# A change to a kernel

A Trainium2 kernel in raw Bass. Each change is traced through the code before it is run; then its result is given, and at the end why.

## The inputs

From the reference program:

~~~python
kernel_name = 'mk_decoder_postln_d2_seqx_r8_69ee01'
~~~

The reference program's inputs, by name, type and shape:

~~~text
x: float32 [32, 128, 128]
ctx_1024: float32 [32, 128, 128]
L0_attn_ln1_g: float32 [128]
L0_attn_ln1_b: float32 [128]
L0_attn_Wqkv: float32 [128, 384]
L0_attn_bqkv: float32 [384]
L0_attn_Wo: float32 [128, 128]
L0_attn_bo: float32 [128]
L0_attn_ln2_g: float32 [128]
L0_attn_ln2_b: float32 [128]
L0_attn_W1: float32 [128, 512]
L0_attn_b1: float32 [512]
L0_attn_W2: float32 [512, 128]
L0_attn_b2: float32 [128]
L0_xattn_W_Q: float32 [16, 128, 8]
L0_xattn_W_K: float32 [16, 128, 8]
L0_xattn_W_V: float32 [16, 128, 8]
L0_xattn_g_w: float32 [128, 128]
L0_xattn_g_b: float32 [128]
L0_xattn_out_w: float32 [128, 128]
L0_xattn_out_b: float32 [128]
L0_ffn_norm1_w: float32 [128]
L0_ffn_norm2_w: float32 [128]
L0_ffn_wq: float32 [128, 128]
L0_ffn_wk: float32 [128, 128]
L0_ffn_wv: float32 [128, 128]
L0_ffn_wo: float32 [128, 128]
L0_ffn_router_w: float32 [128, 8]
L0_ffn_sh_gate: float32 [128, 256]
L0_ffn_sh_up: float32 [128, 256]
L0_ffn_sh_down: float32 [256, 128]
L0_ffn_e_gate: float32 [8, 128, 256]
L0_ffn_e_up: float32 [8, 128, 256]
L0_ffn_e_down: float32 [8, 256, 128]
L1_attn_inW_f: float32 [512, 128]
L1_attn_convW_f: float32 [256, 1, 4]
L1_attn_convB_f: float32 [256]
L1_attn_xpW_f: float32 [40, 256]
L1_attn_dtW_f: float32 [256, 8]
L1_attn_dtB_f: float32 [256]
L1_attn_Alog_f: float32 [256, 16]
L1_attn_Dp_f: float32 [256]
L1_attn_outW_f: float32 [128, 256]
L1_attn_inW_b: float32 [512, 128]
L1_attn_convW_b: float32 [256, 1, 4]
L1_attn_convB_b: float32 [256]
L1_attn_xpW_b: float32 [40, 256]
L1_attn_dtW_b: float32 [256, 8]
L1_attn_dtB_b: float32 [256]
L1_attn_Alog_b: float32 [256, 16]
L1_attn_Dp_b: float32 [256]
L1_attn_outW_b: float32 [128, 256]
L1_xattn_W_Q: float32 [128, 128]
L1_xattn_W_K: float32 [128, 128]
L1_xattn_W_V: float32 [128, 128]
L1_xattn_W_O: float32 [128, 128]
L1_ffn_w_gate: float32 [384, 128]
L1_ffn_w_up: float32 [384, 128]
L1_ffn_w_down: float32 [128, 384]
~~~

## The kernel

This version passes the check below. Parts that the changes do not touch are left out, as marked.

~~~python
from contextlib import ExitStack
import numpy as np
import concourse.bass as bass
from concourse import mybir
ALU = mybir.AluOpType
ACT = mybir.ActivationFunctionType
F32 = mybir.dt.float32
BF16 = mybir.dt.bfloat16
U32 = mybir.dt.uint32
AX_X = mybir.AxisListType.X
B, T, D = 32, 128, 128
G = 4
NG = B // G
GT = G * T
BANK = 512
H, HD = 16, D // 16
QUAD = 32
NJ = T // QUAD
NK = H // NJ
# ... lines 20 to 30 left out
    def sb(self, name, shape, dt=F32):
        return self.stack.enter_context(self.nc.sbuf_tensor(f"{self.stage}_{name}", shape, dt))
    def ps(self, name, shape, dt=F32):
        return self.stack.enter_context(self.nc.psum_tensor(f"{self.stage}_{name}", shape, dt))
    def sem(self, name):
        semaphore = self.nc.alloc_semaphore(f"{self.stage}_{name}")
        COUNTED.append(semaphore)
        return semaphore
class Steps:
    def __init__(self, engine, sem, base=0, per_loop=0):
        self.engine, self.sem, self.base, self.n, self.per_loop = engine, sem, base, 0, per_loop
    def then(self, instruction):
        instruction.then_inc(self.sem, 1)
        self.n += 1
    def settle(self):
        self.engine.wait_ge(self.sem, self.base + self.n)
    def settle_apart(self, passed):
        self.settle()
        self.engine.sem_inc(passed, 1)
    def closed(self):
        assert self.n == self.per_loop, f"the loop's body has {self.n} steps"
# ... lines 52 to 54 left out
    steps.then(nc.vector.scalar_tensor_tensor(out=left, in0=out, scalar=-(q + 1.0), in1=largest, op0=ALU.mult, op1=ALU.add))
# ... lines 56 to 58 left out
    steps.then(nc.vector.scalar_tensor_tensor(out=out, in0=left, scalar=1.0 / q, in1=out, op0=ALU.mult, op1=ALU.add))
# ... lines 60 to 68 left out
def bn(ap, *dims):
    return bass.AP(ap.tensor, ap.offset, [ap.ap[0]] + [list(d) for d in dims])
def spread(ap, n):
    return bass.AP(ap.tensor, ap.offset, list(ap.ap) + [[0, n]])
def repeat(ap, n):
    return bass.AP(ap.tensor, ap.offset, [ap.ap[0], [0, n]] + list(ap.ap[1:]))
# ... lines 75 to 100 left out
    def root(self, nc, pool, c, n):
        pool.wait_ge(self.var_ready, n + 1)
        nc.gpsimd.tensor_tensor(self.rstd[:], self.var[:], c.minus_half[:], ALU.pow).then_inc(self.rstd_ready, 1)
    def apply(self, nc, dve, x, out, n, done):
        dve.wait_ge(self.rstd_ready, n + 1)
        for b in range(G):
            r = self.rstd[:, b:b + 1]
            if self.rms:
                nc.vector.tensor_scalar(out(b), x[:, b, :], r, None, ALU.mult).then_inc(done, 1)
            else:
                nc.vector.tensor_scalar(out(b), x[:, b, :], self.moments[:, b, 0:1], r, ALU.subtract, ALU.mult).then_inc(done, 1)
class Parts:
    SLOTS = 8
    ROWS = 7 * HD
    STEPS = 4
    HALF = 64
# ... lines 117 to 123 left out
        self.qT = m.sb("qT", [T, 2, H // 2, T], BF16)
        self.kT = m.sb("kT", [T, 2, H // 2, T], BF16)
# ... lines 126 to 162 left out
def all_steps(engine, before, step, after=2):
# ... lines 164 to 170 left out
def attention(nc, stage, x_all, y_all, c, p, rope):
    PAIRS, HALF, NS, SLOTS, RING = H // 2, 64, 3, 6, 3
    with ExitStack() as stack:
        m = Mem(nc, stack, stage)
        NP = 4 if rope else 2
        w_qk = m.sb("w_qk", [D, NP, D])
        w_v = m.sb("w_v", [D, D])
        w_o = m.sb("w_o", [D, D])
        gain = m.sb("gain", [D, 2])
        before = Norm(m, "before", rms=not rope)
# ... lines 181 to 187 left out
        v_wide = m.sb("v_wide", [T, 2, G, H, QUAD])
        top = m.sb("top", [T, 2, 2, PAIRS])
# ... lines 190 to 195 left out
        inv = m.sb("inv", [T, H])
        att = m.sb("att", [T, 2 * G, D])
        attT = m.sb("attT", [D, GT])
# ... lines 199 to 208 left out
        ps_s = m.ps("ps_s", [T, 2, NJ, T])
        ps_e = m.ps("ps_e", [T, 2, NJ, T])
        ps_o = m.ps("ps_o", [128, BANK])
        ps_u = m.ps("ps_u", [T, BANK])
        ps_r = m.ps("ps_r", [128, 2, BANK])
        loaded = m.sem("loaded")
# ... lines 215 to 217 left out
        filled = [m.sem(f"filled{bank}") for bank in range(2)]
        taken = [m.sem(f"taken{bank}") for bank in range(2)]
# ... lines 220 to 237 left out
        inv_ready = m.sem("inv_ready")
        att_ready = m.sem("att_ready")
        y_done = m.sem("y_done")
        dve_steps = m.sem("dve_steps")
        block = stack.enter_context(nc.Block())
        LAG_E, LAG_V, LAG_U, LAG_O, LEAD = 4, 5, 6, 2, 2
        FIRST, LAST = -LEAD * G, B + 2 * G
# ... lines 245 to 316 left out
        ALL_LOADED = 16 * p["n_loads"]
        @block.tensor
        def _(pe):
            def fill(key, emit):
                bank, n = AT[key]
                if n > 0:
                    pe.wait_ge(taken[bank], n)
                emit(ps_r[:, bank, :]).then_inc(filled[bank], 1)
            def turn_x(n):
                pe.wait_ge(xn_ready, (n + 1) * G)
                def emit(dst):
                    for b in range(G):
                        last = nc.tensor.transpose(dst[:, b * T:(b + 1) * T], xn[:, b, :], c.ident[:])
                    return last
                fill(("x", n), emit)
            def project(name, n, which):
                if which == 0:
                    bank, at = AT[("x", n)]
                    pe.wait_ge(taken[bank], at + 1)
                    if n == 0:
                        pe.wait_ge(loaded, ALL_LOADED)
                fill((name, n), lambda dst: nc.tensor.matmul(dst, w_qk[:, which, :], xnT[:, n % RING, :], start=True, stop=True))
            def values_in(n):
                def emit(dst):
                    for b in range(G):
                        last = nc.tensor.matmul(dst[:, b * D:(b + 1) * D], xnT[:, n % RING, b * T:(b + 1) * T], w_v[:], start=(b == 0), stop=(b == G - 1), skip_group_check=True)
                    return last
                fill(("v", n), emit)
# ... lines 345 to 382 left out
            def values(b):
# ... lines 384 to 409 left out
            def turn_att(n):
                pe.wait_ge(att_ready, (n + 1) * G)
                def emit(dst):
                    for b in range(G):
                        last = nc.tensor.transpose(dst[:, b * T:(b + 1) * T], att[:, n % 2 * G + b, :], c.ident[:])
                    return last
                fill(("a", n), emit)
            def output(n):
                bank, at = AT[("a", n)]
                pe.wait_ge(taken[bank], at + 1)
                def emit(dst):
                    for b in range(G):
                        last = nc.tensor.matmul(dst[:, b * D:(b + 1) * D], attT[:, b * T:(b + 1) * T], w_o[:], start=(b == 0), stop=(b == G - 1), skip_group_check=True)
                    return last
                fill(("o", n), emit)
# ... lines 425 to 590 left out
        def _(dve):
# ... lines 592 to 638 left out
            def add_x(n):
                bank, at = AT[("o", n)]
                dve.wait_ge(filled[bank], at + 1)
                rows = slice(n * G, (n + 1) * G)
                nc.vector.tensor_tensor(y_all[:, rows, :], ps_r[:, bank, :].rearrange("p (g d) -> p g d", g=G), x_all[:, rows, :], ALU.add).then_inc(taken[bank], 1)
# ... lines 644 to 674 left out
U = 2
def gelu_ffn(nc, stage, x_all, y_all, c, p):
    F = 4 * D
    KF = F // 128
    with ExitStack() as stack:
# ... lines 680 to 685 left out
        before = [Norm(m, f"before{u}") for u in range(U)]
        after = [Norm(m, f"after{u}") for u in range(U)]
# ... lines 688 to 691 left out
        total = m.sb("total", [T, U, G, D])
        ps_a = m.ps("ps_a", [D, U, GT])
        ps_h = m.ps("ps_h", [128, 4, GT])
        ps_y = m.ps("ps_y", [T, U, G, D])
        loaded = m.sem("loaded")
# ... lines 697 to 703 left out
        total_ready = m.sem("total_ready")
        x_ready = m.sem("x_ready")
        dve_steps = m.sem("dve_steps")
        pool_steps = m.sem("pool_steps")
        block = stack.enter_context(nc.Block())
        ALL_LOADED = 16 * 6
# ... lines 710 to 721 left out
        def _(pe):
            pe.wait_ge(loaded, ALL_LOADED)
            def turn(i):
                for u in range(U):
                    for b in range(G):
                        pe.wait_ge(yn_ready, (i * U + u) * G + b + 1)
                        last = nc.tensor.transpose(ps_a[:, u, b * T:(b + 1) * T], yn[:, u, b, :], c.ident[:])
                    last.then_inc(yn_turned, 1)
# ... lines 730 to 750 left out
        def _(act):
            act.wait_ge(loaded, ALL_LOADED)
            def copy_turned(i):
                for u in range(U):
                    act.wait_ge(yn_turned, i * U + u + 1)
                    nc.scalar.activation(ynT[:, u, :], ps_a[:, u, :], ACT.Identity, bias=gain[:, 1:2], scale=gain[:, 0:1]).then_inc(ynT_ready, 1)
# ... lines 757 to 785 left out
        def _(dve):
# ... lines 787 to 807 left out
            HALF = 2 * U * G
# ... lines 809 to 814 left out
def retention(nc, stage, x_all, ctx_dram, c, p):
    with ExitStack() as stack:
# ... lines 817 to 819 left out
        w_o = m.sb("w_o", [D, D])
# ... lines 821 to 825 left out
        xg = m.sb("xg", [T, G, D])
        ctx = m.sb("ctx", [T, G, D])
# ... lines 828 to 831 left out
        v_wide = m.sb("v_wide", [T, G, H, D])
# ... lines 833 to 843 left out
        after = Norm(m, "after")
        ps_s = m.ps("ps_s", [T, NJ, NK, T])
        ps_t = m.ps("ps_t", [T, 2, BANK])
        ps_a = m.ps("ps_a", [T, BANK])
        ps_o = m.ps("ps_o", [T, 3, D])
        loaded = m.sem("loaded")
        arrived = [m.sem(f"arrived{b}") for b in range(G)]
        padded = m.sem("padded")
# ... lines 852 to 860 left out
        scores_ready = m.sem("scores_ready")
# ... lines 862 to 871 left out
        x_ready = m.sem("x_ready")
        dve_steps = m.sem("dve_steps")
        pool_steps = m.sem("pool_steps")
        block = stack.enter_context(nc.Block())
        LOADS = ((w_qg[:, 0:D], p["w_q"]), (w_qg[:, D:2 * D], p["w_g"]), (w_kv[:, 0:D], p["w_k"]), (w_kv[:, D:2 * D], p["w_v"]),
                 (w_o[:], p["w_o"]), (b_g[:], all_rows(p["b_g"])), (b_o[:], all_rows(p["b_o"])),
                 (cos[:], p["cos"]), (sin[:], p["sin"]), (decay[:], p["decay"]))
        ALL_LOADED = 16 * len(LOADS)
# ... lines 880 to 899 left out
        def _(pe):
            pe.wait_ge(loaded, ALL_LOADED)
            def scores(i, b):
                pe.wait_ge(turn_taken, (i * G + b) * 2 + 2)
                if exists(i, b - 1):
                    pe.wait_ge(sim_ready, (i * G + b) * NJ)
                for two in range(NJ // 2):
                    for k in range(NK):
                        for j in (2 * two, 2 * two + 1):
                            r = slice(j % 2 * parts.HALF, j % 2 * parts.HALF + parts.ROWS)
                            pair = 2 * k + two
                            last = nc.tensor.matmul(ps_s[:, j, k, :], parts.kT[r, b % 2, pair, :], parts.qT[r, b % 2, pair, :],
                                                    start=(k == 0), stop=(k == NK - 1), skip_group_check=True)
                            if k == NK - 1:
                                last.then_inc(scores_ready, 1)
# ... lines 915 to 923 left out
            def values(i, b):
                for j in range(NJ):
                    pe.wait_ge(sim_ready, (i * G + b) * NJ + j + 1)
                    for k in range(NK):
                        h = head_at(j, k)
                        r = slice(k * QUAD, (k + 1) * QUAD)
                        last = nc.tensor.matmul(ps_o[r, 0, :], v_wide[:, b % G, h, r], sim[:, b % 2, j, k, :],
                                                start=(j == 0), stop=(j == NJ - 1), skip_group_check=True)
                last.then_inc(pv_ready, 1)
# ... lines 933 to 1018 left out
        def _(dve):
# ... lines 1020 to 1095 left out
            peeled, per_loop = steps.n, p["dve_steps"]
# ... lines 1097 to 1107 left out
def moe(nc, stage, x_all, y_all, c, p):
    E, F = 8, 256
    KF = F // 128
    ORDER = [E] + list(range(E))
    with ExitStack() as stack:
# ... lines 1113 to 1119 left out
        before = Norm(m, "before", rms=True)
        after = Norm(m, "after")
# ... lines 1122 to 1128 left out
        shifted = m.sb("shifted", [T, G, E])
# ... lines 1130 to 1134 left out
        at = m.sb("at", [T, G, 2])
# ... lines 1136 to 1149 left out
        loaded = m.sem("loaded")
# ... lines 1151 to 1165 left out
        exp_ready = m.sem("exp_ready")
# ... lines 1167 to 1169 left out
        x_ready = m.sem("x_ready")
        dve_steps = m.sem("dve_steps")
        passed = m.sem("passed")
        block = stack.enter_context(nc.Block())
        LOADS = ((w_gate[:, 0:E, :], p["e_gate"].rearrange("e d f -> d e f")), (w_gate[:, E, :], p["sh_gate"]),
# ... lines 1175 to 1178 left out
        ALL_LOADED = 16 * len(LOADS)
# ... lines 1180 to 1191 left out
        def _(pe):
            pe.wait_ge(loaded, ALL_LOADED)
            def turn(n):
                for b in range(G):
                    pe.wait_ge(yn_ready, n * G + b + 1)
                    last = nc.tensor.transpose(ps_a[:, b * T:(b + 1) * T], yn[:, b, :], c.ident[:])
                last.then_inc(yn_turned, 1)
# ... lines 1199 to 1238 left out
        def _(act):
            act.wait_ge(loaded, ALL_LOADED)
            def copy_turned(n, after_group):
                act.wait_ge(yn_turned, n + 1)
                if after_group is not None:
                    act.wait_ge(up_ready, (after_group + 1) * (NE * KF))
                nc.scalar.activation(ynT[:], ps_a[:], ACT.Copy, scale=gain[:, 0:1]).then_inc(ynT_ready, 1)
# ... lines 1246 to 1267 left out
            def group(i, more):
                at_i = bass.ds(i * G, G)
                nc.gpsimd.tensor_tensor(skip[:], x_all[:, at_i, :], y_all[:, at_i, :], ALU.add).then_inc(skip_ready, 1)
                if more:
                    before.root(nc, pool, c, i + 1)
                after.root(nc, pool, c, i)
# ... lines 1274 to 1278 left out
        def _(dve):
# ... lines 1280 to 1406 left out
            HEAD, per_loop = p["steps"]
# ... lines 1408 to 1419 left out
    def __init__(self, base, bank=0):
        self.base, self.bank, self.n = base, bank, 0
# ... lines 1422 to 1424 left out
def mamba(nc, stage, x_all, c, p):
    DT, N, R, W = 2, 16, D // 16, 4
    PAD = W - 1
    TP = T + PAD
    C2 = 2
    CH = N // C2
    S = CH * DT
    SLOTS = 4
# ... lines 1433 to 1436 left out
    with ExitStack() as stack:
# ... lines 1438 to 1448 left out
        xg = m.sb("xg", [T, G, D])
        xT = m.sb("xT", [D, 2, G, TP])
# ... lines 1451 to 1472 left out
        total = m.sb("total", [T, G, D])
        after = Norm(m, "after")
        ps_b = m.ps("ps_b", [128, 2, 2, C2, G // 2, T])
        ps_y = m.ps("ps_y", [128, 2, GT])
        ps_t = m.ps("ps_t", [128, 2, BANK])
        loaded = m.sem("loaded")
        prepared = m.sem("prepared")
        a_ready = m.sem("a_ready")
        group_in = m.sem("group_in")
        filled = m.sem("filled")
        taken = m.sem("taken")
# ... lines 1484 to 1500 left out
        total_ready = m.sem("total_ready")
        x_ready = m.sem("x_ready")
        dve_steps = m.sem("dve_steps")
        block = stack.enter_context(nc.Block())
        LOADS = []
# ... lines 1506 to 1519 left out
        ALL_LOADED = 16 * len(LOADS)
        PRO = 15
        PER = 2 * 10 + 2
        PREPARED = 5 + len(LOG1P_PAIRS) + 2 * DT
        ALL_TAKEN = 2
# ... lines 1525 to 1532 left out
        def fillings_before(d, s, more=True):
# ... lines 1534 to 1587 left out
        def _(pe):
            pe.wait_ge(loaded, ALL_LOADED)
            pe.wait_ge(prepared, PREPARED)
            def fill(f, emit):
                seq, bank = f.next()
                pe.wait_ge(taken, seq + 1)
                emit(ps_t[:, bank, :]).then_inc(filled, 1)
                return seq
            def turn_x(f, n):
                pe.wait_ge(group_in, n * 16 + 16)
                def emit(dst):
                    for b in range(G):
                        last = nc.tensor.transpose(dst[:, b * T:(b + 1) * T], xg[:, b, :], c.ident[:])
                    return last
# ... lines 1602 to 1614 left out
            def bc_dt(f, d):
                def emit(dst):
                    for t in range(DT):
                        last = nc.tensor.matmul(dst[0:R + 2 * N, :], w_bc[:, d, t, :], u[:, d, t, :], start=(t == 0), stop=(t == DT - 1))
                    return last
# ... lines 1620 to 1623 left out
            def b_columns(f, d):
                def emit(dst):
                    for at in range(G):
                        for t in range(DT):
                            for odd in range(2):
                                last = nc.tensor.matmul(dst[odd * HT:(odd + 1) * HT, at * N:(at + 1) * N], half_of(u, d, t, at, odd), w_bc[:, d, t, R:R + N],
                                                        start=(t == 0), stop=(t == DT - 1), skip_group_check=True)
                    return last
                fill(f, emit)
            def turn_du(f, d, t):
                def emit(dst):
                    for at in range(G):
                        for odd in range(2):
                            last = nc.tensor.matmul(dst[odd * HT:(odd + 1) * HT, at * 128:(at + 1) * 128], half_of(du, d, t, at, odd), c.ident[:],
                                                    start=True, stop=True, skip_group_check=True)
                    return last
# ... lines 1640 to 1670 left out
            def output(f, n, part):
# ... lines 1672 to 1767 left out
        def _(act):
# ... lines 1769 to 1773 left out
            def take(f, emit):
                seq, bank = f.next()
# ... lines 1776 to 1779 left out
            def copy_x(f):
                def emit(src):
                    src = src.rearrange("p (g t) -> p g t", g=G)
                    nc.scalar.copy(xT[:, 0, :, PAD:TP], src)
                    back = bn(src[:, 0, T - 1:T], (T, G), (-1, T))
                    return nc.scalar.copy(xT[:, 1, :, PAD:TP], back)
# ... lines 1786 to 1799 left out
            def softplus(f, steps, d, t, n):
# ... lines 1801 to 1803 left out
                if t == DT - 1:
                    act.wait_ge(taken, f.base + f.n + ALL_TAKEN)
# ... lines 1806 to 1866 left out
            steps = Steps(act, act_steps)
# ... lines 1868 to 1884 left out
        def _(pool):
            pool.memset(xT[:, :, :, 0:PAD], 0.0).then_inc(prepared, 1)
# ... lines 1887 to 1890 left out
            def spread_b(d, set_chunk):
                chunk = set_chunk % CH
                column = spread(b_col[:, d, :, chunk * C2:(chunk + 1) * C2], HT)
                one = bn(halves[:, 0:1], (0, G), (0, C2), (1, HT))
# ... lines 1895 to 1898 left out
            def group(i, more, first=False):
                for d in range(2):
                    head = d == 0 or more
                    for s in range(S):
# ... lines 1903 to 1905 left out
                        if s % DT == 0:
                            ahead = s // DT + DIAG_AHEAD
                            if ahead == CH and head:
                                pool.wait_ge(taken, taken_by(i, fillings_before(d, AT_BC + 1, more)))
# ... lines 1910 to 1916 left out
                        if s == AT_ROOT and d == 0 and not first:
                            after.root(nc, pool, c, i - 1)
            pool.wait_ge(prepared, PREPARED)
            pool.wait_ge(taken, 1 + 2 * DT + 2 + ALL_TAKEN)
# ... lines 1921 to 1927 left out
            after.root(nc, pool, c, NG - 1)
        @block.vector
        def _(dve):
            dve.wait_ge(loaded, ALL_LOADED)
            for d in range(2):
                nc.vector.tensor_tensor(w_tap[:, d, :, :], w_tap[:, d, :, :], repeat(w_in[:, d, 0:DT * 128], W), ALU.mult).then_inc(prepared, 1)
            nc.vector.tensor_tensor(halves[:], c.ident[:, 0:HT], c.ident[:, HT:T], ALU.add).then_inc(halves_made, 1)
# ... lines 1935 to 1952 left out
            def gating(d, n):
                dve.wait_ge(y_done, (n + 1) * CH)
                src = lambda t: t.rearrange("p r (g t) -> p (r g) t", g=G)
                dst = g[:, d, :, :, :].rearrange("p r g t -> p (r g) t") if d == 0 else bn(g[:, d, 0, 0, T - 1:T], (T, 2 * G), (-1, T))
                nc.vector.tensor_tensor(dst, src(ps_y[:]), src(sz[:, d, :, :]), ALU.mult).then_inc(g_ready, 1)
            def total_of(steps, n, copied):
                dve.wait_ge(taken, copied)
                nc.vector.tensor_tensor(total[:], half[:], x_all[:, bass.ds(n * G, G), :], ALU.add).then_inc(total_ready, 1)
                dve.wait_ge(total_ready, n + 1)
                after.take_moments(nc, steps, total[:])
            def finish(n):
                after.apply(nc, dve, total[:], lambda b: x_all[:, bass.ds(n * G + b, 1), :], n, x_ready)
                dve.wait_ge(x_ready, n * G + G)
            def group(i, more, steps, first=False):
                for d in range(2):
                    head = d == 0 or more
                    nd = 1 - d
                    for s in range(S):
# ... lines 1971 to 1980 left out
                            if s in AT_LOG:
                                log1p(steps, i * 2 + d + 1, s - AT_LOG[0])
                            if s == AT_LOG[-1]:
                                deltas(nd)
                        if d == 0 and not first:
                            if s == AT_TOTAL:
                                total_of(steps, i - 1, taken_by(i, fillings_before(0, AT_OUT + 1, more)))
                            if s == AT_FINISH:
                                finish(i - 1)
            HEAD = len(LOG1P_PAIRS)
            FIRST, per_loop = 2 * HEAD, 2 * HEAD + 2 * G
            steps = Steps(dve, dve_steps)
            for part in range(len(AT_LOG)):
                log1p(steps, 0, part)
            deltas(0)
            assert steps.n == HEAD
            steps = Steps(dve, dve_steps, HEAD)
            group(0, True, steps, first=True)
            assert steps.n == FIRST
            for i in range(1, NG - 1):
                steps = Steps(dve, dve_steps, i * per_loop + HEAD + FIRST - per_loop, per_loop)
                group(i, True, steps)
                steps.closed()
            steps = Steps(dve, dve_steps, (NG - 1) * per_loop + HEAD + FIRST - per_loop)
            group(NG - 1, False, steps)
            gating(1, NG * 2 - 1)
            total_of(steps, NG - 1, taken_by(NG - 1, fillings_before(1, S, False) + 1))
            finish(NG - 1)
def cross_attention(nc, stage, x_all, ctx_dram, c, p):
# ... lines 2010 to 2016 stand in the diff
        w_q = m.sb("w_q", [D, PADDED])
        w_k = m.sb("w_k", [D, PADDED])
        w_v = m.sb("w_v", [D, D])
        w_o = m.sb("w_o", [D, D])
        xg = m.sb("xg", [T, G, D])
        ctx = m.sb("ctx", [T, G, D])
        xT = m.sb("xT", [D, GT])
# ... lines 2024 to 2040 stand in the diff
        padded = m.sem("padded")
        filled = m.sem("filled")
        taken = m.sem("taken")
# ... lines 2044 to 2049 stand in the diff
        v_taken = m.sem("v_taken")
        values_ready = m.sem("values_ready")
        att_ready = m.sem("att_ready")
        out_ready = m.sem("out_ready")
        total_ready = m.sem("total_ready")
        x_ready = m.sem("x_ready")
        dve_steps = m.sem("dve_steps")
        block = stack.enter_context(nc.Block())
        LOADS = ((w_q[:, 0:D], p["w_q"]), (w_k[:, 0:D], p["w_k"]), (w_v[:], p["w_v"]), (w_o[:], p["w_o"]))
# ... lines 2059 to 2246 stand in the diff
    KF = F // 128
    PIECE = KF * GT
    RING = 4
    UP_EARLY = 5
    with ExitStack() as stack:
        m = Mem(nc, stack, stage)
        w_quant = m.sb("w_quant", [128, 3, F])
        w_T = m.sb("w_T", [128, 3, F])
        magic = m.sb("magic", [128, 2])
        amax_part = m.sb("amax_part", [128, 5])
        amax = m.sb("amax", [128, 5])
        scale = m.sb("scale", [128, 5])
        inv = m.sb("inv", [128, 5])
        inv_swish = m.sb("inv_swish", [128, 1])
        scale_both = m.sb("scale_both", [128, 1])
        amax_in = m.sb("amax_in", [128, 2, NG * KF])
        amax_left = m.sb("amax_left", [128, 2])
        amax_piece = m.sb("amax_piece", [128, 2, NG])
        xq = m.sb("xq", [T, 2, G, D])
        xqT = m.sb("xqT", [D, 2, GT])
        gate = m.sb("gate", [128, NG, KF, GT])
        up = m.sb("up", [128, NG, KF, GT])
        sig = m.sb("sig", [128, RING, PIECE])
        hidden = m.sb("hidden", [128, 2, KF, GT])
        total = m.sb("total", [T, 2, G, D])
        res = m.sb("res", [T, 2, G, D])
        after = [Norm(m, f"after{u}") for u in range(2)]
        ps_x = m.ps("ps_x", [128, 2, BANK])
        ps_f = m.ps("ps_f", [128, 2, KF, GT])
        loaded = m.sem("loaded")
# ... lines 2277 to 2300 left out
        total_ready = m.sem("total_ready")
        res_ready = m.sem("res_ready")
        stored = [m.sem(f"stored{u}") for u in range(2)]
        dve_steps = m.sem("dve_steps")
# ... lines 2305 to 2312 left out
        def _(sp):
            sp.dma_start(w_quant[:], c.w_rounded).then_inc(loaded, 16)
# ... lines 2315 to 2320 left out
        def _(pe):
            pe.wait_ge(loaded, 16)
            for n in range(3):
                for k in range(KF):
                    last = nc.tensor.transpose(ps_f[:, 0, n, k * 128:(k + 1) * 128], w_quant[:, n, k * 128:(k + 1) * 128], c.ident[:])
            last.then_inc(w_turned, 1)
            def turn_x(n):
                pe.wait_ge(xq_ready, n + 1)
                for b in range(G):
                    last = nc.tensor.transpose(ps_x[:, n % 2, b * T:(b + 1) * T], xq[:, n % 2, b, :], c.ident[:])
# ... lines 2331 to 2338 left out
            def project_down(n):
                pe.wait_ge(hidden_ready, n + 1)
                if n >= 2:
                    pe.wait_ge(total_ready, n - 1)
                for b in range(G):
                    for k in range(KF):
                        last = nc.tensor.matmul(ps_x[:, n % 2, b * D:(b + 1) * D], hidden[:, n % 2, k, b * T:(b + 1) * T], w_T[:, W_DOWN, k * 128:(k + 1) * 128],
                                                start=(b == 0 and k == 0), stop=(b == G - 1 and k == KF - 1), skip_group_check=True)
# ... lines 2347 to 2356 left out
        def _(act):
            act.wait_ge(w_turned, 1)
            nc.scalar.copy(w_T[:], ps_f[:, 0, :, 0:F]).then_inc(wT_ready, 1)
            def copy_x(n):
                act.wait_ge(xq_turned, n + 1)
                nc.scalar.copy(xqT[:, n % 2, :], ps_x[:, n % 2, :]).then_inc(xqT_ready, 1)
            def copy_ff(n):
                for w, dst in ((W_GATE, gate), (W_UP, up)):
                    for k in range(KF):
                        act.wait_ge(ff_ready, n * 2 * KF + w * KF + k + 1)
                        nc.scalar.copy(dst[:, n, k, :], ps_f[:, w, k, :]).then_inc(ff_taken, 1)
            def sigmoid(n):
# ... lines 2369 to 2374 left out
                nc.scalar.activation(s, s, ACT.Identity, bias=magic[:, 0:1], scale=65536.0).then_inc(sig_steps, 1)
                act.wait_ge(sig_steps, 2 * n + 2)
                nc.scalar.activation(s, s, ACT.Identity, bias=magic[:, 1:2]).then_inc(sig_ready, 1)
            def round_up(n):
                nc.scalar.activation(up_of(n), up_of(n), ACT.Identity, bias=magic[:, 0:1], scale=column_of(inv, A_UP)).then_inc(up_shifted, 1)
                act.wait_ge(up_shifted, n + 1)
                nc.scalar.activation(up_of(n), up_of(n), ACT.Identity, bias=magic[:, 1:2]).then_inc(up_ready, 1)
            def round_swish(n):
                nc.scalar.activation(gate_of(n), gate_of(n), ACT.Identity, bias=magic[:, 0:1], scale=inv_swish[:]).then_inc(swish_shifted, 1)
                act.wait_ge(swish_shifted, n + 1)
                nc.scalar.activation(gate_of(n), gate_of(n), ACT.Identity, bias=magic[:, 1:2]).then_inc(swish_rounded, 1)
            def round_hidden(n):
                if n >= 2:
                    act.wait_ge(down_ready, n - 1)
                nc.scalar.activation(hidden_of(n), gate_of(n), ACT.Identity, bias=magic[:, 0:1], scale=column_of(inv, A_OUT)).then_inc(hidden_shifted, 1)
# ... lines 2390 to 2411 left out
        def _(pool):
            for n, columns in enumerate((slice(A_X, A_X + 1), slice(A_UP, A_GATE + 1), slice(A_SWISH, A_SWISH + 1), slice(A_OUT, A_OUT + 1))):
                pool.wait_ge(part_ready, n + 1)
                nc.gpsimd.partition_all_reduce(amax[:, columns], amax_part[:, columns], 128, bass.bass_isa.ReduceOp.max).then_inc(amax_ready, 1)
            for n in range(NG):
                after[n % 2].root(nc, pool, c, n // 2)
        @block.vector
        def _(dve):
# ... lines 2420 to 2425 left out
            def round_x(n):
# ... lines 2427 to 2431 left out
                nc.vector.tensor_scalar(xq[:, n % 2, :, :], xq[:, n % 2, :, :], MAGIC, column_of(scale, A_X), ALU.subtract, ALU.mult).then_inc(xq_ready, 1)
            def measure(n):
                for w, src in ((W_GATE, gate), (W_UP, up)):
                    for k in range(KF):
                        dve.wait_ge(ff_taken, n * 2 * KF + w * KF + k + 1)
                        nc.vector.tensor_reduce(amax_in[:, 1 - w, n * KF + k:n * KF + k + 1], src[:, n, k, :], AX_X, ALU.max, apply_absolute_value=True).then_inc(ff_measured, 1)
            def round_gate(n):
                steps.then(nc.vector.tensor_scalar(gate_of(n), gate_of(n), column_of(inv, A_GATE), MAGIC, ALU.mult, ALU.add))
                steps.settle()
                nc.vector.tensor_scalar(gate_of(n), gate_of(n), MAGIC, column_of(scale, A_GATE), ALU.subtract, ALU.mult).then_inc(gate_ready, 1)
# ... lines 2442 to 2452 left out
            def add_x(n):
                u = n % 2
                dve.wait_ge(down_ready, n + 1)
                if n >= 2:
                    dve.wait_ge(res_ready, (n - 1) * G)
                nc.vector.scalar_tensor_tensor(out=total[:, u, :, :], in0=ps_x[:, u, :].rearrange("p (g d) -> p g d", g=G), scalar=column_of(scale, A_OUT),
                                               in1=x_all[:, n * G:(n + 1) * G, :], op0=ALU.mult, op1=ALU.add).then_inc(total_ready, 1)
                dve.wait_ge(total_ready, n + 1)
                after[u].take_moments(nc, steps, total[:, u, :, :])
# ... lines 2462 to 2506 left out
def build(nc, a, out):
    with ExitStack() as stack:
        m = Mem(nc, stack, "all")
        c = Consts()
        c.ident = m.sb("ident", [128, 128])
# ... lines 2512 to 2516 left out
        x_all = m.sb("x_all", [T, B, D])
        y_all = m.sb("y_all", [T, B, D])
        c.x_all, c.y_all = x_all, y_all
# ... lines 2520 to 2577 left out
def tables():
# ... lines 2579 to 2589 left out
    scale = (base[None, :] ** power).astype(f)
# ... lines 2591 to 2639 left out
~~~

## The check

Each version is built for the chip and then run in the instruction-level simulator with its race detector on. The run must end, and the outputs must be finite and agree with the reference within bounds. A version can fail by a data race, a semaphore race, a deadlock, NaN or inf, wrong values, a read of memory that it has not written, or a refusal by the build. The simulator fills memory that was never written with NaN and refuses most reads of bytes that still belong to an earlier tile.

## Change 1, to the kernel above

~~~diff
--- before.py
+++ after.py
@@ -2010,7 +2010,9 @@
     XH, XD = 8, D // 8
     XK = XH // NJ
     PAIRS = G // 2
+    NP = NG * PAIRS
     N2 = 2 * T
+    E_SLOTS = 3
     with ExitStack() as stack:
         m = Mem(nc, stack, stage)
         PADDED = D + QUAD - XD
@@ -2024,17 +2026,17 @@
         ctxT = m.sb("ctxT", [D, GT])
         qT = m.sb("qT", [T, XK, GT])
         kT = m.sb("kT", [T, XK, GT])
-        v_wide = m.sb("v_wide", [T, G, XH, D])
-        e = m.sb("e", [T, PAIRS, XH, N2])
-        top = m.sb("top", [T, PAIRS, N2])
-        total_e = m.sb("total_e", [T, PAIRS, N2])
-        inv = m.sb("inv", [T, PAIRS, N2])
-        attT = m.sb("attT", [D, GT])
+        v_wide = m.sb("v_wide", [T, 2, G, XH, D])
+        e = m.sb("e", [T, E_SLOTS, XH, N2])
+        half_e = m.sb("half_e", [T, 2, XH // 2, N2])
+        top = m.sb("top", [T, 2, N2])
+        inv = m.sb("inv", [T, 2, N2])
+        attT = m.sb("attT", [D, PAIRS, N2])
         total = m.sb("total", [T, G, D])
         after = Norm(m, "after")
         ps_s = m.ps("ps_s", [T, NJ, XK, N2])
         ps_t = m.ps("ps_t", [T, 2, BANK])
-        ps_o = m.ps("ps_o", [T, BANK])
+        ps_o = m.ps("ps_o", [T, 2, N2])
         ps_y = m.ps("ps_y", [T, BANK])
         loaded = m.sem("loaded")
         group_in = m.sem("group_in")
@@ -2044,6 +2046,8 @@
         scores_ready = m.sem("scores_ready")
         shifted = m.sem("shifted")
         exp_ready = m.sem("exp_ready")
+        half_ready = m.sem("half_ready")
+        sum_ready = m.sem("sum_ready")
         inv_ready = m.sem("inv_ready")
         att_w_ready = m.sem("att_w_ready")
         v_filled = m.sem("v_filled")
@@ -2059,188 +2063,205 @@
         ALL_LOADED = 16 * len(LOADS)
         PER = 6
         ALL_TAKEN = 2
+        FIRST, LAST = -3, NP + 2 * PAIRS
+        pair_at = lambda n: 0 <= n < NP
+        group_at = lambda i: 0 <= i < NG
         @block.sync
         def _(sp):
+            for dst, src in ((xg, x_all), (ctx, ctx_dram)):
+                sp.dma_start(dst[:], src[:, 0:G, :]).then_inc(group_in, 16)
             for dst, src in LOADS:
                 sp.dma_start(dst, src).then_inc(loaded, 16)
-            for dst, src in ((xg, x_all), (ctx, ctx_dram)):
-                sp.dma_start(dst[:], src[:, 0:G, :]).then_inc(group_in, 16)
-            def next_group(i):
+            for i in range(1, NG):
+                sp.wait_ge(filled, (i - 1) * PER + 2)
                 for dst, src in ((xg, x_all), (ctx, ctx_dram)):
-                    sp.dma_start(dst[:], src[:, bass.ds(i * G, G), :]).then_inc(group_in, 16)
-            sp.wait_ge(filled, 2)
-            next_group(1)
-            for i in range(2, NG):
-                sp.wait_ge(filled, i * PER - PER + 2)
-                next_group(i)
+                    sp.dma_start(dst[:], src[:, i * G:(i + 1) * G, :]).then_inc(group_in, 16)
         @block.tensor
         def _(pe):
-            pe.wait_ge(loaded, ALL_LOADED)
-            pe.wait_ge(padded, 3)
-            def fill(seq, bank, emit):
+            def fill(seq, emit):
                 pe.wait_ge(taken, seq + 1)
-                emit(ps_t[:, bank, :]).then_inc(filled, 1)
+                emit(ps_t[:, seq % 2, :]).then_inc(filled, 1)
             def turn(src):
                 def emit(dst):
                     for b in range(G):
                         last = nc.tensor.transpose(dst[:, b * T:(b + 1) * T], src[:, b, :], c.ident[:])
                     return last
                 return emit
-            def turn_in(n, seq, bank):
-                pe.wait_ge(group_in, n * 32 + 32)
-                fill(seq, bank, turn(xg))
-                fill(seq + 1, 1 - bank, turn(ctx))
-            def project(seq, bank):
-                pe.wait_ge(taken, seq + 2 + ALL_TAKEN)
+            def turn_in(i):
+                pe.wait_ge(group_in, i * 32 + 32)
+                fill(i * PER, turn(xg))
+                fill(i * PER + 1, turn(ctx))
+            def project(i):
+                pe.wait_ge(taken, i * PER + 2 + ALL_TAKEN)
                 for o, (w, src) in enumerate(((w_q, xT), (w_q, xT), (w_k, ctxT), (w_k, ctxT))):
                     k = o % 2
-                    fill(seq + 2 + o, (bank + o) % 2, lambda dst: nc.tensor.matmul(dst, w[:, k * XD:k * XD + T], src[:], start=True, stop=True))
-            def values_in():
+                    fill(i * PER + 2 + o, lambda dst: nc.tensor.matmul(dst, w[:, k * XD:k * XD + T], src[:], start=True, stop=True))
+            def values_in(i):
+                if i >= 3:
+                    pe.wait_ge(total_ready, i - 2)
+                pe.wait_ge(taken, i * PER + 2 + ALL_TAKEN)
                 for b in range(G):
                     last = nc.tensor.matmul(ps_y[:, b * D:(b + 1) * D], ctxT[:, b * T:(b + 1) * T], w_v[:],
                                             start=(b == 0), stop=(b == G - 1), skip_group_check=True)
                 last.then_inc(v_filled, 1)
-            def scores(i, pair, first=False):
-                if not (first and pair == 0):
-                    pe.wait_ge(shifted, i * PAIRS + pair)
-                for n in range(2):
-                    t = slice((pair * 2 + n) * T, (pair * 2 + n + 1) * T)
+            def scores(n):
+                i, pair = n // PAIRS, n % PAIRS
+                if pair == 0:
+                    pe.wait_ge(taken, (i + 1) * PER + ALL_TAKEN)
+                if n > 0:
+                    pe.wait_ge(shifted, n)
+                for b in range(2):
+                    t = slice((pair * 2 + b) * T, (pair * 2 + b + 1) * T)
                     for k in range(XK):
                         for j in range(NJ):
                             r = slice(j * QUAD, j * QUAD + XD)
-                            last = nc.tensor.matmul(ps_s[:, j, k, n * T:(n + 1) * T], kT[r, k, t], qT[r, k, t],
-                                                    start=(n == 0 and k == 0), stop=(n == 1 and k == XK - 1), skip_group_check=True)
+                            last = nc.tensor.matmul(ps_s[:, j, k, b * T:(b + 1) * T], kT[r, k, t], qT[r, k, t],
+                                                    start=(b == 0 and k == 0), stop=(b == 1 and k == XK - 1), skip_group_check=True)
                 last.then_inc(scores_ready, 1)
-            def values(i, pair):
-                pe.wait_ge(att_w_ready, i * PAIRS + pair + 1)
-                for n in range(2):
-                    b = pair * 2 + n
+            def sum_heads(n):
+                pe.wait_ge(half_ready, n + 1)
+                if n > 0:
+                    pe.wait_ge(inv_ready, n)
+                if n >= 2:
+                    pe.wait_ge(att_ready, n - 1)
+                for j in range(XH // 2):
+                    last = nc.tensor.matmul(ps_o[:, 1, :], c.ident[:], half_e[:, n % 2, j, :], start=(j == 0), stop=(j == XH // 2 - 1), skip_group_check=True)
+                last.then_inc(sum_ready, 1)
+            def values(n):
+                i, pair = n // PAIRS, n % PAIRS
+                if pair == 0:
+                    pe.wait_ge(v_taken, i + 1)
+                pe.wait_ge(att_w_ready, n + 1)
+                if n > 0:
+                    pe.wait_ge(att_ready, n)
+                pe.wait_ge(inv_ready, min(n + 2, NP))
+                for b in range(2):
                     for at in range(XK):
                         for quad in range(NJ):
                             h = quad * XK + at
                             r = slice(quad * QUAD, (quad + 1) * QUAD)
-                            last = nc.tensor.matmul(ps_o[r, b * T:(b + 1) * T], v_wide[:, b, h, r], e[:, pair, h, n * T:(n + 1) * T],
-                                                    start=(b == 0 and at == 0), stop=(b == G - 1 and at == XK - 1), skip_group_check=True)
-                if pair == PAIRS - 1:
-                    last.then_inc(values_ready, 1)
+                            last = nc.tensor.matmul(ps_o[r, 0, b * T:(b + 1) * T], v_wide[:, i % 2, pair * 2 + b, h, r], e[:, n % E_SLOTS, h, b * T:(b + 1) * T],
+                                                    start=(b == 0 and at == 0), stop=(b == 1 and at == XK - 1), skip_group_check=True)
+                last.then_inc(values_ready, 1)
             def output(i):
-                pe.wait_ge(att_ready, i + 1)
+                pe.wait_ge(att_ready, (i + 1) * PAIRS)
+                pe.wait_ge(v_taken, min(i + 2, NG - 1) + 1)
+                if i > 0:
+                    pe.wait_ge(total_ready, i)
                 for b in range(G):
-                    last = nc.tensor.matmul(ps_y[:, b * D:(b + 1) * D], attT[:, b * T:(b + 1) * T], w_o[:],
+                    last = nc.tensor.matmul(ps_y[:, b * D:(b + 1) * D], attT[:, b // 2, b % 2 * T:(b % 2 + 1) * T], w_o[:],
                                             start=(b == 0), stop=(b == G - 1), skip_group_check=True)
                 last.then_inc(out_ready, 1)
-            def group(i, more, second=False):
-                first = isinstance(i, int) and i == 0
-                seq = i * PER + PER
-                pe.wait_ge(taken, seq + ALL_TAKEN)
-                scores(i, 0, first)
-                if not first:
-                    values(i - 1, 1)
-                if not first and not second:
-                    pe.wait_ge(total_ready, i - 1)
-                values_in()
-                if more:
-                    turn_in(i + 1, seq, 0)
-                pe.wait_ge(v_taken, i + 1)
-                if not first:
-                    output(i - 1)
-                scores(i, 1)
-                values(i, 0)
-                if more:
-                    project(seq, 0)
-            turn_in(0, 0, 0)
-            project(0, 0)
-            group(0, True)
-            group(1, True, second=True)
-            for i in range(2, NG - 1):
-                group(i, True)
-            group(NG - 1, False)
-            values(NG - 1, 1)
-            pe.wait_ge(total_ready, NG - 1)
-            output(NG - 1)
+            for n in range(FIRST, LAST + 1):
+                i, even = n // PAIRS, n % PAIRS == 0
+                if pair_at(n + 1):
+                    scores(n + 1)
+                if even and group_at(i - 2):
+                    output(i - 2)
+                if pair_at(n - 2):
+                    values(n - 2)
+                if even and group_at(i + 1):
+                    if i + 1 == 0:
+                        pe.wait_ge(loaded, ALL_LOADED)
+                        pe.wait_ge(padded, 4)
+                    project(i + 1)
+                if not even:
+                    if group_at(i + 1):
+                        values_in(i + 1)
+                    if group_at(i + 2):
+                        turn_in(i + 2)
+                if pair_at(n):
+                    sum_heads(n)
         @block.scalar
         def _(act):
             act.sem_inc(taken, ALL_TAKEN)
-            def copy_out(seq, bank, dst):
+            def copy_out(seq, dst):
                 act.wait_ge(filled, seq + 1)
-                nc.scalar.copy(dst, ps_t[:, bank, :]).then_inc(taken, 1)
-            def copy_turned(seq, bank):
-                copy_out(seq, bank, xT[:])
-                copy_out(seq + 1, 1 - bank, ctxT[:])
-            def copy_projected(seq, bank):
-                for o, dst in enumerate((qT[:, 0, :], qT[:, 1, :], kT[:, 0, :], kT[:, 1, :])):
-                    copy_out(seq + 2 + o, (bank + o) % 2, dst)
-            def exp(i, pair):
-                act.wait_ge(shifted, i * PAIRS + pair + 1)
-                nc.scalar.activation(e[:, pair, :, :], e[:, pair, :, :], ACT.Exp, scale=XD ** -0.5).then_inc(exp_ready, 1)
-            def copy_attention(i):
-                act.wait_ge(values_ready, i + 1)
-                nc.scalar.copy(attT[:], ps_o[:]).then_inc(att_ready, 1)
-            def group(i, more, first=False):
-                seq = i * PER + PER
-                exp(i, 0)
-                if not first:
-                    copy_attention(i - 1)
+                nc.scalar.copy(dst, ps_t[:, seq % 2, :]).then_inc(taken, 1)
+            def exp(n):
+                act.wait_ge(shifted, n + 1)
+                nc.scalar.activation(e[:, n % E_SLOTS, :, :], e[:, n % E_SLOTS, :, :], ACT.Exp, scale=XD ** -0.5).then_inc(exp_ready, 1)
+            def copy_attention(n):
+                act.wait_ge(values_ready, n + 1)
+                nc.scalar.copy(attT[:, n % PAIRS, :], ps_o[:, 0, :]).then_inc(att_ready, 1)
+            def copy_values(i):
                 act.wait_ge(v_filled, i + 1)
-                nc.scalar.copy(bn(v_wide[:, 0, 0, 0:1], (XH * D, G), (D + XD, XH), (1, XD)), ps_y[:].rearrange("p (g h d) -> p g h d", g=G, h=XH))\
+                nc.scalar.copy(bn(v_wide[:, i % 2, 0, 0, 0:1], (XH * D, G), (D + XD, XH), (1, XD)), ps_y[:].rearrange("p (g h d) -> p g h d", g=G, h=XH))\
                     .then_inc(v_taken, 1)
-                if more:
-                    copy_turned(seq, 0)
-                exp(i, 1)
-                if more:
-                    copy_projected(seq, 0)
-            act.wait_ge(padded, 3)
-            copy_turned(0, 0)
-            copy_projected(0, 0)
-            group(0, True, first=True)
-            for i in range(1, NG - 1):
-                group(i, True)
-            group(NG - 1, False)
-            copy_attention(NG - 1)
+            for n in range(FIRST, LAST + 1):
+                i, even = n // PAIRS, n % PAIRS == 0
+                if pair_at(n):
+                    exp(n)
+                if pair_at(n - 2):
+                    copy_attention(n - 2)
+                if even and group_at(i + 1):
+                    for o, dst in enumerate((qT[:, 0, :], qT[:, 1, :], kT[:, 0, :], kT[:, 1, :])):
+                        copy_out((i + 1) * PER + 2 + o, dst)
+                if not even:
+                    if group_at(i + 1):
+                        if i + 1 < 2:
+                            act.wait_ge(padded, 4)
+                        copy_values(i + 1)
+                    if group_at(i + 2):
+                        copy_out((i + 2) * PER, xT[:])
+                        copy_out((i + 2) * PER + 1, ctxT[:])
         @block.gpsimd
         def _(pool):
             pool.memset(w_q[:, D:PADDED], 0.0).then_inc(padded, 1)
             pool.memset(w_k[:, D:PADDED], 0.0).then_inc(padded, 1)
-            pool.memset(v_wide[:], 0.0).then_inc(padded, 1)
-            def group(i, first=False):
-                for pair in range(PAIRS):
-                    pool.wait_ge(inv_ready, i * PAIRS + pair + 1)
-                    nc.gpsimd.tensor_tensor(e[:, pair, :, :], e[:, pair, :, :], repeat(inv[:, pair, :], XH), ALU.mult).then_inc(att_w_ready, 1)
-                if not first:
-                    after.root(nc, pool, c, i - 1)
-            group(0, first=True)
-            for i in range(1, NG):
-                group(i)
-            after.root(nc, pool, c, NG - 1)
+            for slot in range(2):
+                pool.memset(v_wide[:, slot, :, :, :], 0.0).then_inc(padded, 1)
+            def add_half(n):
+                pool.wait_ge(exp_ready, n + 1)
+                if n >= 2:
+                    pool.wait_ge(sum_ready, n - 1)
+                nc.gpsimd.tensor_tensor(half_e[:, n % 2, :, :], e[:, n % E_SLOTS, 0:XH // 2, :], e[:, n % E_SLOTS, XH // 2:XH, :], ALU.add).then_inc(half_ready, 1)
+            def weigh(n):
+                pool.wait_ge(inv_ready, n + 1)
+                nc.gpsimd.tensor_tensor(e[:, n % E_SLOTS, :, :], e[:, n % E_SLOTS, :, :], repeat(inv[:, n % 2, :], XH), ALU.mult).then_inc(att_w_ready, 1)
+            for n in range(FIRST, LAST + 1):
+                i, even = n // PAIRS, n % PAIRS == 0
+                if pair_at(n):
+                    add_half(n)
+                if pair_at(n - 1):
+                    weigh(n - 1)
+                if not even and group_at(i - 2):
+                    after.root(nc, pool, c, i - 2)
         @block.vector
         def _(dve):
-            def pairs(steps, i):
-                for pair in range(PAIRS):
-                    dve.wait_ge(scores_ready, i * PAIRS + pair + 1)
-                    s = ps_s[:].rearrange("p j k n -> p (j k) n")
-                    steps.then(nc.vector.tensor_reduce(top[:, pair, :], s.rearrange("p h n -> p n h"), AX_X, ALU.max))
-                    steps.settle()
-                    nc.vector.tensor_tensor(e[:, pair, :, :], s, repeat(top[:, pair, :], XH), ALU.subtract).then_inc(shifted, 1)
-                    dve.wait_ge(exp_ready, i * PAIRS + pair + 1)
-                    steps.then(nc.vector.tensor_reduce(total_e[:, pair, :], e[:, pair, :, :].rearrange("p h n -> p n h"), AX_X, ALU.add))
-                    steps.settle()
-                    nc.vector.reciprocal(inv[:, pair, :], total_e[:, pair, :]).then_inc(inv_ready, 1)
-            def finish(steps, i):
+            steps = Steps(dve, dve_steps)
+            def shift(n):
+                dve.wait_ge(scores_ready, n + 1)
+                s = ps_s[:].rearrange("p j k n -> p (j k) n")
+                steps.then(nc.vector.tensor_reduce(top[:, n % 2, :], s.rearrange("p h n -> p n h"), AX_X, ALU.max))
+                steps.settle()
+                if n >= E_SLOTS:
+                    dve.wait_ge(values_ready, n - E_SLOTS + 1)
+                nc.vector.tensor_tensor(e[:, n % E_SLOTS, :, :], s, repeat(top[:, n % 2, :], XH), ALU.subtract).then_inc(shifted, 1)
+            def invert(n):
+                dve.wait_ge(sum_ready, n + 1)
+                if n >= 2:
+                    dve.wait_ge(att_w_ready, n - 1)
+                nc.vector.reciprocal(inv[:, n % 2, :], ps_o[:, 1, :]).then_inc(inv_ready, 1)
+            def add_x(i):
                 dve.wait_ge(out_ready, i + 1)
-                nc.vector.tensor_tensor(total[:], ps_y[:].rearrange("p (g d) -> p g d", g=G), x_all[:, bass.ds(i * G, G), :], ALU.add)\
-                    .then_inc(total_ready, 1)
+                if i > 0:
+                    dve.wait_ge(x_ready, i * G)
+                nc.vector.tensor_tensor(total[:], ps_y[:].rearrange("p (g d) -> p g d", g=G), x_all[:, i * G:(i + 1) * G, :], ALU.add).then_inc(total_ready, 1)
                 dve.wait_ge(total_ready, i + 1)
                 after.take_moments(nc, steps, total[:])
-                after.apply(nc, dve, total[:], lambda b: x_all[:, bass.ds(i * G + b, 1), :], i, x_ready)
-                dve.wait_ge(x_ready, i * G + G)
-            PAIR_STEPS, per_loop = 2 * PAIRS, 2 * PAIRS + 2 * G
-            pairs(Steps(dve, dve_steps), 0)
-            for i in range(1, NG):
-                steps = Steps(dve, dve_steps, i * per_loop + PAIR_STEPS - per_loop, per_loop)
-                pairs(steps, i)
-                finish(steps, i - 1)
-                steps.closed()
-            finish(Steps(dve, dve_steps, (NG - 1) * per_loop + PAIR_STEPS), NG - 1)
+            for n in range(FIRST, LAST + 1):
+                i, even = n // PAIRS, n % PAIRS == 0
+                if pair_at(n):
+                    shift(n)
+                if pair_at(n - 1):
+                    invert(n - 1)
+                if even and group_at(i - 3):
+                    after.apply(nc, dve, total[:], lambda b: x_all[:, (i - 3) * G + b:(i - 3) * G + b + 1, :], i - 3, x_ready)
+                if not even and group_at(i - 2):
+                    add_x(i - 2)
+            after.apply(nc, dve, total[:], lambda b: x_all[:, (NG - 1) * G + b:(NG - 1) * G + b + 1, :], NG - 1, x_ready)
+            dve.wait_ge(x_ready, NG * G)
 MAGIC = 1.5 * 2.0 ** 23
 def quant_ffn(nc, stage, x_all, out_dram, c, p):
     F = 3 * 128
~~~

### Trace

1. Hunks in order.
 - Constants: `NP = NG * PAIRS` = 16, `E_SLOTS = 3`.
 - Buffers: `v_wide` and `half_e` get two slots, `e` three; `top`, `inv` and `attT` are indexed by pair; `total_e` goes; `ps_o` becomes [T, 2, 256].
 - Semaphores: `half_ready`, `sum_ready` added.
 - Schedule: `FIRST, LAST = -3, NP + 2 * PAIRS` = -3, 20.
 - SP: group 0 loads come first; the rest become a flat loop.
 - PE: skewed loop over n, new `sum_heads`, values and sums in one bank.
 - ACT: the same loop; `padded` is now 4.
 - Pool: `add_half`, `weigh`, roots in the loop.
 - DVE: `shift`, `invert`, `add_x`, applies in the loop, one apply after it.

2. Space. `v_wide` 32 KiB, `e` 24, `half_e` 8, `top`/`inv`/`attT` 2 each; `qT`/`kT` 4 each; the rest is small, so the stage is near 90 KiB beside `x_all` and `y_all` at 16 KiB each. The printed `quant_ffn` buffers are larger. PSUM: 4 + 2 + 1 + 1 banks, unchanged. Closed.

3. Do turned inputs and projections survive reuse? `fill(0)` waits taken 1 and `fill(2)` waits taken 3, with taken starting at 2. `project(0)` waits 4, so both copies are done. `scores(0)` waits 8. On PE `scores(2i+1)` precedes `project(i+1)`, and the copies over `qT` wait for the later `filled`. `values_in(i)` precedes `turn_in(i+1)`, which protects `ctxT`. SP reloads `xg` only after `filled` reaches `(i - 1) * PER + 2`; `turn_in` waits for the full 32 of each group. Closed by PE completion order, which the Trainium skill's TensorE page states.

4. Does the shared bank `ps_o` collide or lose a sum? The Trainium skill's PSUM page says `first_mm` clears bits, not data, over bank × quadrants, and that any two engines in one bank × quadrant collide. At n=2: `values(0)` waits inv_ready 2, so the reciprocal of pair 1 is over. `sum_heads(2)` waits inv_ready 2 and att_ready 1, so ACT's copy of pair 0 is over. `invert(2)` waits sum_ready 3; `values(1)` at n=3 waits inv_ready 3 and att_ready 1. No two groups are open at once in one bank × quadrant, since PE issues `values` and `sum_heads` each whole. In `values`, b=1 finds clear bits and overwrites. At the end `values(15)` waits inv_ready 16. Closed by `pe.wait_ge(inv_ready, min(n + 2, NP))`.

5. Does `e` get overwritten early? `shift(3)` waits values_ready 1, hence `values(0)`, `weigh(0)` and the earlier readers are done. `add_half(n)` waits sum_ready n-1 before reusing its slot. `weigh(n)` overwrites `e` only after inv_ready n+1, downstream of half_ready n+1. Four matmuls by the identity over heads 0..3 plus 4..7 give the old eight-head sum. `reciprocal` from PSUM is on VectorE, and Pool touches SBUF only. Closed.

6. `v_wide` and `ps_y`. `copy_values(2)` waits v_filled 3; `values_in(2)` follows `values(1)` on PE at n=3, so slot 0 is free. `values_in(1)` has no `v_taken` wait: does it overwrite `ps_y` under ACT's read? It waits taken 10, met by the copy of seq 7, which ACT issues after `copy_values(0)`; ACT is strict FIFO, and the printed `copy_x` likewise lets one later increment cover an earlier ACT copy. From i=3, `total_ready` orders it. `output(0)` waits v_taken 3, supplied at n=3. `attT` is overwritten by `copy_attention(2)` only after `values(2)`, issued behind `output(0)`. Closed, on ACT order for i=1, 2.

7. Deadlock, middle trip n=5. PE: `scores(6)` needs shifted 6 and taken 26 (projection at n=4); `values(3)` needs att_w_ready 4 and inv_ready 5; `values_in(3)` needs total_ready 1; `sum_heads(5)` needs half_ready 6 and att_ready 4. DVE: `shift(5)` needs values_ready 3 from PE n=4; `invert(4)` needs sum_ready 5 from n=4; `add_x(0)` needs out_ready 1 from n=4. Pool reaches `add_half(5)` and `weigh(4)` before `root(0)`. No cycle.

8. Last trips on DVE. `add_x(7)` runs at n=19 (i=9). At n=20, i=10, even, `if even and group_at(i - 3)` is `group_at(7)`: true, because `range(FIRST, LAST + 1)` includes 20. So `after.apply(..., i - 3, x_ready)` for group 7 runs inside the loop. Then the line after the loop runs `after.apply(... NG - 1, x_ready)` again. Is anything between them? `apply` opens with `dve.wait_ge(rstd_ready, n + 1)`, already met at 8. No `x_ready` wait stands between the two.

9. Consequence. Inputs `total`, `moments` and `rstd` are unchanged, so the rewritten values are equal; no wrong value follows. But `x_all` rows 28..31 are written twice by VectorE with no wait. `x_ready` goes to 32 after the first set and to 36 after the second, while the last wait is `dve.wait_ge(x_ready, NG * G)` = 32. That wait is met by the first set and proves nothing about the last four writes. The Trainium skill's VectorE page warns that the gap between DVE instructions is not a data-visibility fence; it speaks of reads after writes and does not say so for two writes. The code itself waits on `x_ready` in `add_x` before reusing `total` on the same engine, which suggests same-engine overlaps are counted. A next stage reading `x_all` also relies on the block's end, whose handling is not printed.

10. Weighing. Ring slots, banks and waits all close. The one fault is the doubled apply of group 7: certain to be issued, harmless to the values, with two unordered writes to the same rows and a final wait four increments short. A race report on `x_all` is the likelier result; a pass remains quite possible if writes of one engine count as ordered and the block's end drains. A semaphore complaint about increments 33..36 is a lesser possibility.

Verdict before the run: it fails with a data race (chance of passing: 42 in 100).

### Result

The version failed with a data race.

~~~text
RaceCondition: Single-core race (core 0)
WRITE(all_x_all) without proper synchronization with prior op WRITE(all_x_all) which is DVE instruction #2917, but this WRITE is only synchronized with DVE instructions through #2916.
Prior Instruction I-28507 : DVE TensorScalarPtr wait:S[xat_after_rstd_ready]>=8 out=[dt.float32@all_x_all_set+3584:[[4096, 128], [1, 128]]] in=[dt.float32@xat_total_set:[[512, 128], [1, 128]], dt.float32@xat_after_moments_set:[[8, 128], [1, 1]], dt.float32@xat_after_rstd_set:[[4, 128], [1, 1]]] op0=AluOpType.subtract reverse0=False op1=AluOpType.mult reverse1=False apply_transpose=False is_tensor_scalar_addr=False is_scalar_tensor_tensor=False is_tensor_tensor_scan=False negate_second_output=False  update:S[xat_x_ready]++1
Current Instruction I-28512 : DVE TensorScalarPtr wait:S[xat_after_rstd_ready]>=8 out=[dt.float32@all_x_all_set+3584:[[4096, 128], [1, 128]]] in=[dt.float32@xat_total_set:[[512, 128], [1, 128]], dt.float32@xat_after_moments_set:[[8, 128], [1, 1]], dt.float32@xat_after_rstd_set:[[4, 128], [1, 1]]] op0=AluOpType.subtract reverse0=False op1=AluOpType.mult reverse1=False apply_transpose=False is_tensor_scalar_addr=False is_scalar_tensor_tensor=False is_tensor_tensor_scan=False negate_second_output=False  update:S[xat_x_ready]++1
~~~

## Trying a fix

Steps 8 and 9 found it: both writes, `I-28507` and `I-28512`, are VectorE writes at `all_x_all_set+3584`, which is row 28, the first of group 7. The apply after the loop is the surplus one; the loop's apply at n=20 already covers the group.

~~~diff
--- before.py
+++ after.py
@@ -2261,5 +2261,4 @@
                 if not even and group_at(i - 2):
                     add_x(i - 2)
-            after.apply(nc, dve, total[:], lambda b: x_all[:, (NG - 1) * G + b:(NG - 1) * G + b + 1, :], NG - 1, x_ready)
             dve.wait_ge(x_ready, NG * G)
 MAGIC = 1.5 * 2.0 ** 23
~~~

Each group is now applied once, for n = 6, 8, ..., 20, so `x_ready` ends at 8 * 4 = 32 and the final wait counts every write. No buffer or other semaphore count changes. The reported race came at the last writes of this stage, so most of its other orderings had already been exercised. What remains is a fault hidden in the later stage or in the final comparison. Chance of passing: 92 in 100.

The patched version passed the check.

The run confirms that the race is gone and that no further fault shows in the check; the patched version was not run on a chip. The patch cures the fault: it removes the surplus writes, adds no wait and gives up no part of the change and no overlap. By the code, running the DVE loop over `range(FIRST, LAST)`, so that n = 20 is not reached, and keeping the epilogue call would mend it too; that version was not run.

## Why change 1 failed

The rule that decides the case comes from the message: in this check a second VectorE write to the same bytes needs a wait that covers the first, or an explicit drain between them. `rstd_ready` counts Pool's roots, and the eighth root comes before both writes, so it cannot supply that.

Before the change, `finish` was called once for each group and ended with `dve.wait_ge(x_ready, i * G + G)`, so no row was written twice.

Harm on a chip is not shown by the pair itself, whose values are equal; whether the last four writes finish before the next stage reads is not run.

The trace in hindsight. The forecast was right. Steps 8 and 9 decided it and hold. The message settles the doubt left in step 9 for two VectorE writes to the same bytes: without a wait or an explicit drain between them they are reported. Step 9's remark on the block's end rests on code not printed. Step 6 closed `values_in(1)` on ACT's FIFO order; the patched version, which keeps those lines, passed, so the check raised nothing there, and that settles nothing about a chip.

To carry over. When a loop is re-skewed and its range extended to drain the pipeline, run the last trip by hand against every epilogue call that remains, and compare the increments issued with the final wait.
